# Halving the recurrence block: TD=2 (T=8, ROWS=16, NB=8), a narrower selector build and a rescheduled second-layer matmul sequence

A Trainium2 kernel in raw Bass, reviewed for correctness before it was run.

## The reference

~~~python
import numpy as np
import jax
import jax.numpy as jnp
def _softmax(x, axis=-1):
    return jax.nn.softmax(x, axis=axis)
def _gelu(x):
    return jax.nn.gelu(x, approximate=True)
def _silu(x):
    return jax.nn.silu(x)
def _sigmoid(x):
    return jax.nn.sigmoid(x)
def _layernorm(x, axis=-1, eps=1e-05):
    m = jnp.mean(x, axis=axis, keepdims=True)
    v = jnp.var(x, axis=axis, keepdims=True)
    return (x - m) / jnp.sqrt(v + eps)
def _scatter_add(tgt, idx, src, axis=0):
    return tgt.at[idx].add(src)
def _segment_sum(src, seg, n):
    return jax.ops.segment_sum(src, seg, n)
kernel_name = 'mk_cond_resid_d2_seqx_r4_0dcb30'
def setup_inputs(seed: int=0):
    np.random.seed(seed)
    _w = jnp.asarray
    def _rec_inputs():
        import jax
        import jax.numpy as jnp
        _rk = jax.random.key(seed)
        x = -0.000125 + 0.9999 * jax.random.normal(jax.random.fold_in(_rk, 1), (2, 1024, 256), jnp.float32)
        _lenS = 1024 - jax.random.randint(jax.random.fold_in(_rk, 7), (2,), 0, max(1, 1024 // 4) + 1, jnp.int32)
        _lenS2 = 1024 - jax.random.randint(jax.random.fold_in(_rk, 8), (2,), 0, max(1, 1024 // 4) + 1, jnp.int32)
        cond_1024 = -0.00493535 + 1.00056 * jax.random.normal(jax.random.fold_in(_rk, 11), (2, 256), jnp.float32)
        return (x, cond_1024)
    x, cond_1024 = _rec_inputs()
    def _L0_cond_setup():
        import jax, jax.numpy as jnp
        import numpy as np
        N, T, D, H = (64, 128, 256, 256)
        def lstm_scan(x, h0, Wx, Wh, b):
            xW = jnp.einsum('ntd,dg->ntg', x, Wx) + b
            Hdim = h0.shape[1]
            c0 = jnp.zeros_like(h0)
            def step(carry, xw_t):
                prev_h, prev_c = carry
                a = xw_t + prev_h @ Wh
                i = jax.nn.sigmoid(a[:, :Hdim])
                f = jax.nn.sigmoid(a[:, Hdim:2 * Hdim])
                o = jax.nn.sigmoid(a[:, 2 * Hdim:3 * Hdim])
                g = jnp.tanh(a[:, 3 * Hdim:])
                next_c = f * prev_c + i * g
                next_h = o * jnp.tanh(next_c)
                return ((next_h, next_c), next_h)
            _, hs = jax.lax.scan(step, (h0, c0), jnp.swapaxes(xW, 0, 1))
            return jnp.swapaxes(hs, 0, 1)
        key = jax.random.key(seed)
        k1, k2, k3, k4 = jax.random.split(key, 4)
        x = jax.random.normal(k1, (N, T, D), dtype=jnp.float32)
        h0 = jax.random.normal(k2, (N, H), dtype=jnp.float32)
        Wx = jax.random.normal(k3, (D, 4 * H), dtype=jnp.float32) / np.sqrt(D)
        Wh = jax.random.normal(k4, (H, 4 * H), dtype=jnp.float32) / np.sqrt(H)
        b = jnp.zeros((4 * H,), dtype=jnp.float32)
        return {'x': x, 'h0': h0, 'Wx': Wx, 'Wh': Wh, 'b': b}
    _L0_cond_all = _L0_cond_setup()
    _L0_cond_in = {k: v for k, v in _L0_cond_all.items() if k in ('Wx', 'Wh', 'b')}
    del _L0_cond_all
    def _L1_cond_setup():
        import jax, jax.numpy as jnp
        import numpy as np
        IN_FEATURES = 256
        OUT_FEATURES = 256
        BATCH = 32
        SEQ = 256
        EPS = 1e-08
        key = jax.random.key(seed)
        k1, k2, k3 = jax.random.split(key, 3)
        Efou = jax.random.normal(k1, (BATCH, SEQ, IN_FEATURES), dtype=jnp.float32)
        y = jax.random.normal(k2, (BATCH, IN_FEATURES), dtype=jnp.float32)
        weight = jax.random.normal(k3, (IN_FEATURES, OUT_FEATURES), dtype=jnp.float32)
        return {'Efou': Efou, 'y': y, 'weight': weight}
    _L1_cond_all = _L1_cond_setup()
    _L1_cond_in = {k: v for k, v in _L1_cond_all.items() if k in ('weight',)}
    del _L1_cond_all
    return {'x': x, 'cond_1024': cond_1024, 'L0_cond_Wx': _L0_cond_in['Wx'], 'L0_cond_Wh': _L0_cond_in['Wh'], 'L0_cond_b': _L0_cond_in['b'], 'L1_cond_weight': _L1_cond_in['weight']}
def reference(x, cond_1024, L0_cond_Wx, L0_cond_Wh, L0_cond_b, L1_cond_weight):
    import jax
    import jax.numpy as jnp
    def _L0_cond_ref(x, h0, Wx, Wh, b):
        import jax, jax.numpy as jnp
        import numpy as np
        N, T, D, H = (64, 128, 256, 256)
        def lstm_scan(x, h0, Wx, Wh, b):
            xW = jnp.einsum('ntd,dg->ntg', x, Wx) + b
            Hdim = h0.shape[1]
            c0 = jnp.zeros_like(h0)
            def step(carry, xw_t):
                prev_h, prev_c = carry
                a = xw_t + prev_h @ Wh
                i = jax.nn.sigmoid(a[:, :Hdim])
                f = jax.nn.sigmoid(a[:, Hdim:2 * Hdim])
                o = jax.nn.sigmoid(a[:, 2 * Hdim:3 * Hdim])
                g = jnp.tanh(a[:, 3 * Hdim:])
                next_c = f * prev_c + i * g
                next_h = o * jnp.tanh(next_c)
                return ((next_h, next_c), next_h)
            _, hs = jax.lax.scan(step, (h0, c0), jnp.swapaxes(xW, 0, 1))
            return jnp.swapaxes(hs, 0, 1)
        return lstm_scan(x, h0, Wx, Wh, b)
    def _L1_cond_ref(Efou, y, weight):
        import jax, jax.numpy as jnp
        import numpy as np
        IN_FEATURES = 256
        OUT_FEATURES = 256
        BATCH = 32
        SEQ = 256
        EPS = 1e-08
        scale = 1.0 / np.sqrt(np.float32(weight.shape[0]))
        ys = y * scale
        d = jax.lax.rsqrt(jnp.einsum('bi,io->bo', ys * ys, weight * weight) + EPS)
        out = jnp.einsum('bsi,io->bso', Efou * ys[:, None, :], weight) * d[:, None, :]
        return out
    x = x + _L0_cond_ref(x, cond_1024, L0_cond_Wx, L0_cond_Wh, L0_cond_b)
    x = x + _L1_cond_ref(x, cond_1024, L1_cond_weight)
    return x
_drawn_inputs = setup_inputs
def setup_inputs(seed=0):
    import zlib
    import numpy as np
    out = dict(_drawn_inputs(seed))
    spreads = {'L0_cond_b': (0.0, 0.1)}
    factors = {}
    for name, (base, spread) in spreads.items():
        noise = np.random.default_rng([zlib.crc32(name.encode()), seed]).standard_normal(out[name].shape)
        drawn = base * np.exp(spread * noise) if base else spread * noise
        out[name] = jnp.asarray(drawn.astype(out[name].dtype))
    for name, factor in factors.items():
        out[name] = (out[name] * factor).astype(out[name].dtype)
    return out
~~~

## The kernel before

This version passed the check below.

~~~python
import concourse.bass as bass
from concourse import mybir
from contextlib import ExitStack
P = 128
F32 = mybir.dt.float32
ACT = mybir.ActivationFunctionType
ALU = mybir.AluOpType
def build(nc, x, cond, Wx, Wh, b, w, out):
    B, SEQ, D = x.shape
    K = D // P
    TD = 1
    G = 4
    Q = P // G
    T = Q // B // TD
    ROWS = T * B
    SETS = 2
    NB = 4
    BODY = NB * T
    R = BODY
    NBODY = SEQ // BODY
    I_, F_, O_, G_ = range(G)
    NU, NF = 3 * B, 2 * B
    NT = NU + NF + B
    SEL = ([(3 * bb + 1, G_, bb) for bb in range(B)] + [(3 * bb + 2, I_, bb) for bb in range(B)]
           + [(NU + 2 * bb + 1, F_, bb) for bb in range(B)] + [(NU + NF + bb, O_, bb) for bb in range(B)])
    CW, C0 = 16, 3
    XSTEP = 1
    YSTEPS = list(range(4, 10))
    YDONE = YSTEPS[-1] + 1
    WARM = 2
    XS = 64
    TM = 64
    HC = 2 * K
    ctx = ExitStack()
    with ctx:
        def sb(name, shape):
            return ctx.enter_context(nc.sbuf_tensor(name, shape, F32))
        def sem(name):
            return ctx.enter_context(nc.semaphore(name))
        wx_sb = sb("wx_sb", [P, K, G * D])
        wh_sb = sb("wh_sb", [P, K, G * D])
        bias_sb = sb("bias_sb", [P, G * D])
        ready = sb("ready", [P, HC])
        ones = sb("ones", [P, Q])
        ident = sb("ident", [P, P])
        sel = sb("sel", [P, T, NT])
        xin = sb("xin", [P, D])
        xT = sb("xT", [P, K, SEQ + R, B])
        xblk = sb("xblk", [P, SETS, K, T, B])
        hst = sb("hst", [P, SETS, K, T * (Q + B)])
        xn = sb("xn", [P, K, B, R])
        gates = sb("gates", [P, K, P])
        ucst = sb("ucst", [P, NU])
        cell = sb("cell", [P, K, CW])
        tanhc = sb("tanhc", [P, K, B])
        condT = sb("condT", [P, K, B])
        ysq = sb("ysq", [P, K, B])
        yscale = sb("yscale", [P, K, B])
        w_sb = sb("w_sb", [P, K, D])
        wsq = sb("wsq", [P, K, D])
        dm = sb("dm", [P, B, D])
        wmod = sb("wmod", [P, B, K, D])
        ores = sb("ores", [P, NBODY + 1, D])
        pA = [[ctx.enter_context(nc.psum_tensor(f"pA{s}{j}", [P, 512], F32)) for j in range(K)] for s in range(SETS)]
        pT = [ctx.enter_context(nc.psum_tensor(f"pT{j}", [P, 512], F32)) for j in range(K)]
        pX = [ctx.enter_context(nc.psum_tensor(f"pX{s}", [P, 512], F32)) for s in range(2)]
        s_wx, s_wh, s_b, s_c, s_w, s_out = (sem(n) for n in ("s_wx", "s_wh", "s_b", "s_c", "s_w", "s_out"))
        s_x = sem("s_x")
        s_ms, s_id, s_xT, s_xTc, s_scale, s_setup = (sem(n) for n in ("s_ms", "s_id", "s_xT", "s_xTc", "s_scale", "s_setup"))
        s_xb, s_fill, s_hcopied = (sem(n) for n in ("s_xb", "s_fill", "s_hcopied"))
        s_a = [sem(f"s_a{j}") for j in range(K)]
        s_sa = [sem(f"s_sa{j}") for j in range(K)]
        s_t = [sem(f"s_t{j}") for j in range(K)]
        s_u = [sem(f"s_u{j}") for j in range(K)]
        s_cell = [sem(f"s_cell{j}") for j in range(K)]
        s_kept = [sem(f"s_kept{j}") for j in range(K)]
        s_th = [sem(f"s_th{j}") for j in range(K)]
        s_h = [sem(f"s_h{j}") for j in range(K)]
        s_ysq, s_dmp, s_sqrt, s_dm, s_wm, s_xn, s_y, s_yc, s_yd = (
            sem(n) for n in ("s_ysq", "s_dmp", "s_sqrt", "s_dm", "s_wm", "s_xn", "s_y", "s_yc", "s_yd"))
        block = ctx.enter_context(nc.Block())
        def chunk(q, j):
            return slice(q * D + j * P, q * D + (j + 1) * P)
        def hcols(ls, j):
            blk, t = divmod(ls, T)
            return hst[:, blk % SETS, j, (Q + B) * t:(Q + B) * t + B]
        @block.sync
        def _(sp):
            def load(body):
                for bb in range(B):
                    sp.dma_start(xin[bb * R:(bb + 1) * R, :], x[bb, bass.ds(body * R, R), :]).then_inc(s_x, 16)
            def store(body):
                for bb in range(B):
                    sp.dma_start(out[bb, bass.ds(body * R, R), :],
                                 ores[bb * R:(bb + 1) * R, bass.ds(body + 1, 1), :].rearrange("p o d -> p (o d)")).then_inc(s_out, 16)
            load(0)
            sp.dma_start(w_sb[:, :, :], w.rearrange("(k p) o -> p k o", p=P)).then_inc(s_w, 16)
            sp.dma_start(wx_sb[:, :, :], Wx.rearrange("(k p) g -> p k g", p=P)).then_inc(s_wx, 16)
            for body in (1, 2):
                sp.wait_ge(s_xT, K * body)
                load(body)
            with sp.Fori(1, NBODY - 2) as it:
                sp.wait_ge(s_xT, it * K + 2 * K)
                load(it + 2)
                sp.wait_ge(s_yc, it + 1)
                store(it - 1)
            sp.wait_ge(s_xT, NBODY * K)
            load(NBODY - 1)
            for body in range(NBODY - 3, NBODY):
                sp.wait_ge(s_yc, body + 2)
                store(body)
            sp.wait_ge(s_out, 16 * B * NBODY)
        @block.gpsimd
        def _(pool):
            pool.memset(ident[:, :], 0.0).then_inc(s_ms, 1)
            pool.wait_ge(s_ms, 1)
            pool.affine_select(out=ident[:, :], in_=ident[:, :], compare_op=ALU.not_equal, fill=1.0,
                               base=0, pattern=[[-1, P]], channel_multiplier=1).then_inc(s_id, 1)
            for n in range(HC):
                pool.memset(ready[:, n:n + 1], 0.0).then_inc(s_hcopied, 1)
            pool.wait_ge(s_xTc, K)
            pool.tensor_copy(xblk[:, 0, :, :, :], xT[:, :, 0:T, :]).then_inc(s_xb, 1)
            with pool.Fori(0, NBODY) as it:
                for n in range(NB):
                    st = n % SETS
                    blk = it * NB + n
                    pool.wait_ge(s_fill, blk + 1)
                    pool.wait_ge(s_hcopied, blk * HC + HC)
                    if n == NB - 1:
                        pool.wait_ge(s_xTc, it * K + 2 * K)
                    pool.tensor_copy(xblk[:, 1 - st, :, :, :], xT[:, :, bass.ds((it * NB + (n + 1)) * T, T), :]).then_inc(s_xb, 1)
                    for j in range(K):
                        pool.wait_ge(s_h[j], (it * NB + (n + 1)) * T + 1)
                    if n == 0:
                        pool.wait_ge(s_y, it + 1)
                    for j in range(K):
                        diag = [hst[:, m, j, :].rearrange("p (t c) -> p t c", c=Q + B)[:, :, 0:B] for m in range(SETS)]
                        xnj = xn[:, j, :, n * T:(n + 1) * T].rearrange("p b t -> p t b")
                        pool.tensor_tensor(xnj[:, 0:T - 1, :], xblk[:, st, j, 0:T - 1, :],
                                           diag[st][:, 1:T, :], ALU.add).then_inc(s_hcopied, 1)
                        pool.tensor_tensor(xnj[:, T - 1:T, :], xblk[:, st, j, T - 1:T, :],
                                           diag[1 - st][:, 0:1, :], ALU.add).then_inc(s_hcopied, 1)
        @block.scalar
        def _(act):
            for bb in range(B):
                act.dma_start(condT[:, :, bb], cond[bb, :].rearrange("(k p) -> p k", p=P),
                              allow_slow_non_contiguous=True).then_inc(s_c, 16)
            act.wait_ge(s_setup, 1)
            act.dma_start(bias_sb[0:1, :], b.rearrange("(a n) -> a n", a=1)).then_inc(s_b, 16)
            act.dma_start(wh_sb[:, :, :], Wh.rearrange("(k p) g -> p k g", p=P)).then_inc(s_wh, 16)
            act.wait_ge(s_dmp, 1)
            act.activation(dm[:, :, :], pX[0][:, :].rearrange("p (b d) -> p b d", b=B), ACT.Sqrt).then_inc(s_sqrt, 1)
            def result(slot):
                act.wait_ge(s_y, slot + 1)
                act.activation(ores[:, bass.ds(slot, 1), :].rearrange("p o d -> p (o d)"), pX[0][:, 0:D], ACT.Copy).then_inc(s_yc, 1)
            with act.Fori(0, NBODY) as it:
                i = it * BODY
                for ls in range(BODY):
                    st, t = divmod(ls, T)
                    st %= SETS
                    for j in range(K):
                        act.wait_ge(s_a[j], i + (ls + 1))
                        for lo in range(0, P, TM):
                            act.activation(gates[:, j, lo:lo + TM], pA[st][j][:, lo:lo + TM], ACT.Sigmoid).then_inc(s_sa[j], 1)
                    for j in range(K):
                        act.wait_ge(s_cell[j], i + (ls + 1))
                        act.activation(tanhc[:, j, :], pT[j][:, NT + 1:NT + NF:2], ACT.Tanh, scale=2.0).then_inc(s_th[j], 1)
                    if ls == YDONE:
                        result(it)
            result(NBODY)
        @block.tensor
        def _(pe):
            def transposes(k):
                pe.transpose(pX[1][:, k * P:(k + 1) * P], xin[:, k * P:(k + 1) * P], ident[:, :]).then_inc(s_xT, 1)
            pe.wait_ge(s_id, 1)
            pe.wait_ge(s_x, 16 * B)
            for k in range(K):
                transposes(k)
            pe.wait_ge(s_ysq, 1)
            for bb in range(B):
                for k in range(K):
                    last = pe.matmul(pX[0][:, bb * D:(bb + 1) * D], ysq[:, k, bb:bb + 1].broadcast_to([P, P]), wsq[:, k, :],
                                     start=(k == 0), stop=(k == K - 1))
            last.then_inc(s_dmp, 1)
            def fill(st, j, part):
                for q in range(G):
                    d = pA[st][j][q * Q:(q + 1) * Q, 0:P]
                    if part > 0:
                        d = pA[st][j][q * Q:q * Q + ROWS, 0:P]
                    if part == 0:
                        last = pe.matmul(d, ones[:, :], bias_sb[:, chunk(q, j)], start=True, stop=False, skip_group_check=True)
                    else:
                        last = pe.matmul(d, xblk[:, st, part - 1, :, :], wx_sb[:, part - 1, chunk(q, j)], start=False,
                                         stop=False, skip_group_check=True)
                return last
            FILLS = [(j, part) for j in range(K) for part in range(1 + K)]
            def rec(st, t, j, k, lo=0, hi=P):
                M = B * (t + 1)
                for q in range(G):
                    last = pe.matmul(pA[st][j][q * Q:q * Q + M, lo:hi], hst[:, st, k, Q * t:Q * t + M],
                                     wh_sb[:, k, q * D + j * P + lo:q * D + j * P + hi],
                                     start=False, stop=True, skip_group_check=True)
                return last
            pe.wait_ge(s_scale, 3)
            pe.wait_ge(s_xb, 1)
            for j, part in FILLS:
                last = fill(0, j, part)
            last.then_inc(s_fill, 1)
            LAYER = ([(k, wmod, lo) for k in range(K) for lo in range(0, D, P)] + [(k, ident, k * P) for k in range(K)])
            def layer(n):
                k, what, lo = LAYER[n]
                for bb in range(B):
                    rhs = ident[:, :] if what is ident else wmod[:, bb, k, lo:lo + P]
                    last = pe.matmul(pX[0][bb * R:(bb + 1) * R, lo:lo + P], xn[:, k, bb, :], rhs, start=(n == 0),
                                     stop=(n == len(LAYER) - 1), skip_group_check=True)
                if n == len(LAYER) - 1:
                    last.then_inc(s_y, 1)
            with pe.Fori(0, NBODY) as it:
                i = it * BODY
                for ls in range(BODY):
                    blk, t = divmod(ls, T)
                    st = blk % SETS
                    pe.wait_ge(s_h[0], i + (ls + 1))
                    rec(st, t, 0, 0)
                    rec(st, t, 1, 0, 0, XS)
                    pe.wait_ge(s_h[1], i + (ls + 1))
                    rec(st, t, 0, 1).then_inc(s_a[0], 1)
                    rec(st, t, 1, 0, XS, P)
                    rec(st, t, 1, 1).then_inc(s_a[1], 1)
                    for j in range(K):
                        pe.wait_ge(s_kept[j], i + (ls + 1))
                        for n in range(P // TM):
                            lo = n * TM
                            pe.wait_ge(s_sa[j], (i + ls) * (P // TM) + (n + 1))
                            last = pe.matmul(pT[j][lo:lo + TM, 0:NT], gates[:, j, lo:lo + TM], sel[:, t, :], start=True, stop=True)
                        last.then_inc(s_t[j], 1)
                    work = 0
                    n = t - (T - len(FILLS))
                    if n >= 0:
                        work = 1
                        if n == 0:
                            pe.wait_ge(s_xb, it * NB + (blk + 2))
                        last = fill(1 - st, *FILLS[n])
                        if n == len(FILLS) - 1:
                            last.then_inc(s_fill, 1)
                    if ls == XSTEP:
                        pe.wait_ge(s_x, it * (16 * B) + 2 * 16 * B)
                        for k in range(K):
                            transposes(k)
                    if ls in YSTEPS:
                        work = 1
                        if ls == YSTEPS[0]:
                            pe.wait_ge(s_hcopied, it * (NB * HC) + HC)
                        layer(YSTEPS.index(ls))
                    for _ in range(WARM - work):
                        pe.matmul(pX[0 if ls < YSTEPS[0] else 1][0:Q, 3 * P:4 * P], ones[:, :], wh_sb[:, 0, 0:P], start=True, stop=True)
            pe.wait_ge(s_hcopied, (NBODY * NB + 1) * HC)
            for n in range(len(LAYER)):
                layer(n)
        @block.vector
        def _(dve):
            dve.memset(bias_sb[:, :], 0.0).then_inc(s_setup, 1)
            dve.memset(ones[:, :], 1.0).then_inc(s_scale, 1)
            dve.memset(hst[:, :, :, :], 0.0).then_inc(s_setup, 1)
            dve.memset(sel[:, :, :], 0.0).then_inc(s_setup, 1)
            dve.memset(cell[:, :, :], 0.0).then_inc(s_setup, 1)
            dve.memset(ucst[:, :], 0.0).then_inc(s_setup, 1)
            dve.wait_ge(s_setup, 5)
            dve.memset(ucst[:, 0:NU:3], 1.0)
            dve.memset(ucst[:, 1:NU:3], -0.5).then_inc(s_setup, 1)
            dve.wait_ge(s_id, 1)
            for n, q, bb in SEL:
                dve.tensor_copy(sel[:, :, n], ident[:, q * Q + bb:(q + 1) * Q:B])
            dve.memset(xn[:, :, :, :], 0.0).then_inc(s_setup, 1)
            def untangle(k, row):
                dve.wait_ge(s_xT, row // R * K + K)
                dve.tensor_copy(xT[:, k, bass.ds(row, R), :].rearrange("p t b -> p b t"),
                                pX[1][:, k * P:(k + 1) * P].rearrange("p (b t) -> p b t", b=B)).then_inc(s_xTc, 1)
            for k in range(K):
                untangle(k, 0)
            dve.wait_ge(s_c, 16 * B)
            dve.tensor_scalar(yscale[:, :, :], condT[:, :, :], 1.0 / D ** 0.5, None, ALU.mult).then_inc(s_yd, 1)
            dve.wait_ge(s_yd, 1)
            dve.tensor_tensor(ysq[:, :, :], yscale[:, :, :], yscale[:, :, :], ALU.mult).then_inc(s_yd, 1)
            dve.wait_ge(s_yd, 2)
            dve.wait_ge(s_w, 16)
            dve.tensor_tensor(wsq[:, :, :], w_sb[:, :, :], w_sb[:, :, :], ALU.mult).then_inc(s_ysq, 1)
            dve.wait_ge(s_wx, 16)
            dve.wait_ge(s_wh, 16)
            dve.wait_ge(s_b, 16)
            gsl = slice(G_ * D, (G_ + 1) * D)
            dve.tensor_scalar(bias_sb[:, gsl], bias_sb[:, gsl], 2.0, None, ALU.mult)
            dve.tensor_scalar(wx_sb[:, :, gsl], wx_sb[:, :, gsl], 2.0, None, ALU.mult).then_inc(s_scale, 1)
            dve.tensor_scalar(wh_sb[:, :, gsl], wh_sb[:, :, gsl], 2.0, None, ALU.mult).then_inc(s_scale, 1)
            dve.wait_ge(s_sqrt, 1)
            dve.reciprocal(dm[:, :, :], dm[:, :, :]).then_inc(s_dm, 1)
            dve.wait_ge(s_dm, 1)
            for bb in range(B):
                for k in range(K):
                    dve.scalar_tensor_tensor(out=wmod[:, bb, k, :], in0=w_sb[:, k, :], scalar=yscale[:, k, bb:bb + 1],
                                             in1=dm[:, bb, :], op0=ALU.mult, op1=ALU.mult).then_inc(s_wm, 1)
            dve.wait_ge(s_wm, B * K)
            for j in range(K):
                dve.memset(tanhc[:, j, :], 0.0).then_inc(s_kept[j], 1)
                dve.tensor_copy(hcols(0, j), condT[:, j, :]).then_inc(s_h[j], 1)
            with dve.Fori(0, NBODY) as it:
                i = it * BODY
                for ls in range(BODY):
                    blk, t = divmod(ls, T)
                    if t == T - 1:
                        dve.wait_ge(s_hcopied, it * (NB * HC) + (blk + 1) * HC)
                    for step, j in (("u", 0), ("cell", 0), ("u", 1), ("h", 0), ("cell", 1), ("keep", 0), ("h", 1), ("keep", 1)):
                        if step == "u":
                            dve.wait_ge(s_t[j], i + (ls + 1))
                            dve.tensor_tensor_scan(cell[:, j, C0:C0 + 11:2], pT[j][:, 0:NU], ucst[:, :], 0.0,
                                                   ALU.mult, ALU.add).then_inc(s_u[j], 1)
                        elif step == "cell":
                            dve.wait_ge(s_u[j], i + (ls + 1))
                            dve.tensor_tensor_scan(pT[j][:, NT:NT + NF], pT[j][:, NU:NU + NF],
                                                   cell[:, j, C0 + 1:C0 + 11:3], 0.0, ALU.mult, ALU.add).then_inc(s_cell[j], 1)
                        elif step == "keep":
                            dve.wait_ge(s_cell[j], i + (ls + 1))
                            dve.tensor_copy(cell[:, j, C0 + 1:C0 + 8:6], pT[j][:, NT + 1:NT + NF:2]).then_inc(s_kept[j], 1)
                        else:
                            dve.wait_ge(s_th[j], i + (ls + 1))
                            dve.tensor_tensor(hcols(ls + 1, j), tanhc[:, j, :], pT[j][:, NU + NF:NT], ALU.mult).then_inc(s_h[j], 1)
                    if ls == XSTEP + 1:
                        for k in range(K):
                            untangle(k, (it + 1) * R)
_INS = ['x', 'cond_1024', 'L0_cond_Wx', 'L0_cond_Wh', 'L0_cond_b', 'L1_cond_weight']
_OUTS = [((2, 1024, 256), 'float32')]
def kernel(**inputs):
    import numpy as _np
    import concourse.bacc as _bacc
    from concourse import mybir as _mybir
    from concourse.bass_utils import run_bass_kernel_spmd as _run
    nc = _bacc.Bacc("TRN2", target_bir_lowering=False, num_devices=1)
    arrays, args = {}, []
    for name in _INS:
        a = _np.ascontiguousarray(inputs[name])
        arrays[f"in_{name}_dram"] = a
        args.append(nc.dram_tensor(f"in_{name}_dram", a.shape, _mybir.dt.from_np(a.dtype), kind="ExternalInput").ap())
    for i, (shape, dtype) in enumerate(_OUTS):
        dt = _mybir.dt.from_np(_np.dtype(dtype))
        args.append(nc.dram_tensor(f"out_{i}_dram", shape, dt, kind="ExternalOutput").ap())
    build(nc, *args)
    r = _run(nc, [arrays], core_ids=[0])
    got = tuple(r.results[0][f"out_{i}_dram"] for i in range(len(_OUTS)))
    return got[0]
~~~

## The change

The change shortens each recurrence block from 16 to 8 time steps. The input fill and the accumulating recurrent matmuls then touch at most 16 rows of each 32-row gate group, while a body stays at 64 steps. Eight blocks replace four, and the selector is built from only the `ROWS` live columns of each quadrant. The six second-layer matmul groups move to steps 8, 9, 16, 17, 24 and 25, the first two steps of a block, which the six input fills at t=2..7 leave free.

~~~diff
--- before.py
+++ after.py
@@ -7,15 +7,15 @@
 ALU = mybir.AluOpType
 def build(nc, x, cond, Wx, Wh, b, w, out):
     B, SEQ, D = x.shape
     K = D // P
-    TD = 1
+    TD = 2
     G = 4
     Q = P // G
     T = Q // B // TD
     ROWS = T * B
     SETS = 2
-    NB = 4
+    NB = 8
     BODY = NB * T
     R = BODY
     NBODY = SEQ // BODY
     I_, F_, O_, G_ = range(G)
@@ -24,9 +24,9 @@
     SEL = ([(3 * bb + 1, G_, bb) for bb in range(B)] + [(3 * bb + 2, I_, bb) for bb in range(B)]
            + [(NU + 2 * bb + 1, F_, bb) for bb in range(B)] + [(NU + NF + bb, O_, bb) for bb in range(B)])
     CW, C0 = 16, 3
     XSTEP = 1
-    YSTEPS = list(range(4, 10))
+    YSTEPS = [8, 9, 16, 17, 24, 25]
     YDONE = YSTEPS[-1] + 1
     WARM = 2
     XS = 64
     TM = 64
@@ -269,9 +269,9 @@
             dve.memset(ucst[:, 0:NU:3], 1.0)
             dve.memset(ucst[:, 1:NU:3], -0.5).then_inc(s_setup, 1)
             dve.wait_ge(s_id, 1)
             for n, q, bb in SEL:
-                dve.tensor_copy(sel[:, :, n], ident[:, q * Q + bb:(q + 1) * Q:B])
+                dve.tensor_copy(sel[:, :, n], ident[:, q * Q + bb:q * Q + ROWS:B])
             dve.memset(xn[:, :, :, :], 0.0).then_inc(s_setup, 1)
             def untangle(k, row):
                 dve.wait_ge(s_xT, row // R * K + K)
                 dve.tensor_copy(xT[:, k, bass.ds(row, R), :].rearrange("p t b -> p b t"),
~~~

## The check

The check is the build for the chip, then a run in the instruction-level simulator with its race detector on. The run must end, and the outputs must be finite and agree with the reference within bounds. The ways it can end:

A. it passes
B. a data race: two accesses to the same memory (SBUF, PSUM or DRAM) that nothing orders, a PSUM bank conflict among them
C. a semaphore race: a wait that different increments can meet, or an increment or clear that is not ordered with a wait and can change what the wait sees
D. deadlock or hang: instructions wait on each other for ever, whether the build finds the cycle, the simulator stops, or the run times out
E. NaN or inf turns up in an output or on the way
F. wrong values: finite, but they differ from the reference by more than the check allows
G. a read of memory that was never written or still holds another tile's data, or an access out of bounds
H. the build refuses the kernel: no space, an operand or instruction that the hardware rules do not allow, or a check of the builder such as low-precision accumulation
I. the chip stops the program with an error

## The review, before the run

**Sizes.** B=2, K=2, Q=32, T=8, ROWS=16, NB=8, BODY=R=64, NBODY=16, HC=4. `FILLS` and `LAYER` each have 6 entries.

**Shapes, safe.**
- `ident[:, q * Q + bb:q * Q + ROWS:B]` gives 8 columns, matching `sel[:, :, n]` with T=8. The old bound would have given 16.
- The `fill` operand `xblk[:, st, part - 1, :, :]` has 16 columns, matching output rows `q * Q:q * Q + ROWS`.
- Part 0 still writes all 32 rows with `start=True`. Rows 16..31 therefore hold finite bias, and zeros in `sel` discard them.
- The `rec` window `Q*t : Q*t+2(t+1)` holds only the h at column 34t, and the rest is zero. The previous h lies below 32t for t<17.
- The last `xT` read ends at row 1032, inside 1088.
- NB is even, so the set parity carries over the body edge.

**PSUM, safe.** Eight banks are used, as before. `fill(1 - st, ...)` now starts at t=2. PE has already waited on `s_sa` for the last step of the previous block, so ACT has finished with `pA[1-st]`. Warm-up matmuls use `pX[0]` for ls<8 and `pX[1]` afterwards, later than the untangle at ls=2. `result` reads at ls=26, after `s_y`.

**hst reuse, safe as a hazard.** At t=T-1 of block g, DVE waits for `s_hcopied` ≥ 4(g+1). That means Pool has finished block g-1 before set (g+1)%2 is overwritten.

**Least trusted: `s_y` against Pool's block 0.** Pool protects `xn` with `if n == 0: pool.wait_ge(s_y, it + 1)`. The only increment of `s_y` inside the loop comes from `layer(5)`, which runs at `YSTEPS[-1]`.

Before the change that was ls=9, inside block 0 (ls 0..15). Pool's wait was met without Pool having to reach block 1. Now it is ls=25, inside block 3, while Pool still holds in block 0.

Body 0, with numbers:
- Pool's initial copy makes `s_xb`=1. Block n=0 finds `s_fill`≥1 and `s_hcopied`≥4, copies `xblk[:, 1]` and makes `s_xb`=2.
- Pool then waits for `s_h[j]` ≥ 9, which DVE reaches after ls=7. Next it waits for `s_y` ≥ 1, and `s_y` is 0.
- PE at ls=2 (blk 0) needs `s_xb` ≥ 2 and passes. At ls=8 it needs `s_hcopied` ≥ 4, met by the `ready` memsets. `layer(0)` and `layer(1)` run at ls=8 and 9.
- PE at ls=10 (blk=1, t=2, n=0) executes `pe.wait_ge(s_xb, it * NB + (blk + 2))`, which is `s_xb` ≥ 3. The third increment is Pool's copy in block n=1, which comes after its `s_y` wait in program order.
- PE therefore never reaches ls=16, 17, 24 or 25, and `s_y` stays 0. PE waits for Pool and Pool waits for PE.

A second cycle stands behind the first. DVE at ls=15 waits for `s_hcopied` ≥ 8, which needs Pool's block-0 additions. PE at ls=16 needs `s_h[0]` ≥ 17, which needs DVE's ls=15.

No other engine breaks the cycle. ACT and DVE run through ls=10, then wait on `s_a` and `s_t`. SP waits on `s_xT` and `s_yc`.

One remedy is to land the final layer before ls=10 of a body with T=8; another would have Pool run the next `xblk` copies ahead of its `s_y` wait, and then DVE's `s_hcopied` bound must be relaxed too.

**Earlier failures.** Up to ls=10 every executed access has the same ordering as before, only at other steps. No unwritten byte is read, and no operand breaks a size or partition rule. The stop should come before any output is judged.

**Chances.** A 2%, B 1%, C 1%, D 93%, E 0%, F 1%, G 1%, H 1%, I 0%.

Forecast: D

## The result

The version deadlocked.

~~~text
DeadlockException: Deadlock detected!
simulate(): machine quiescent with 43 timeline(s) still parked — deadlock:
  core 0 I-1700: parked on DeviceAcquire { device: Engine { engine: PE, component: WAIT_STAGE }, role: OTHER, parts: DeviceParts { mask: 65535, mode: 0 } }
  core 0 I-1700: parked on SemWait { wait: SyncWait { sync_type: semaphore, id: 113, ant_name: Some("s_xb"), wait_mode: sem_ge_reg, wait_value: None, wait_reg: Some("PE_tmp_1697") }, receive_overhead_ns: 29 }
  core 0 I-1701: parked on DeviceAcquire { device: Engine { engine: PE, component: WAIT_STAGE }, role: OTHER, parts: DeviceParts { mask: 65535, mode: 0 } }
  core 0 I-1702: parked on DeviceAcquire { device: Engine { engine: PE, component: WAIT_STAGE }, role: OTHER, parts: DeviceParts { mask: 65535, mode: 0 } }
  core 0 I-1703: parked on DeviceAcquire { device: Engine { engine: PE, component: WAIT_STAGE }, role: OTHER, parts: DeviceParts { mask: 65535, mode: 0 } }
  core 0 I-1704: parked on DeviceAcquire { device: Engine { engine: PE, component: WAIT_STAGE }, role: OTHER, parts: DeviceParts { mask: 65535, mode: 0 } }
  core 0 I-1706: parked on DeviceAcquire { device: Engine { engine: PE, component: WAIT_STAGE }, role: OTHER, parts: DeviceParts { mask: 65535, mode: 0 } }
  core 0 I-174: parked on SemWait { wait: SyncWait { sync_type: semaphore, id: 138, ant_name: Some("s_y"), wait_mode: sem_ge_reg, wait_value: None, wait_reg: Some("Pool_tmp_171") }, receive_overhead_ns: 35 }
  core 0 I-175: parked on DeviceAcquire { device: Engine { engine: Pool, component: WAIT_STAGE }, role: OTHER, parts: DeviceParts { mask: 65535, mode: 0 } }
  core 0 I-176: parked on DeviceAcquire { device: Engine { engine: Pool, component: WAIT_STAGE }, role: OTHER, parts: DeviceParts { mask: 65535, mode: 0 } }
  core 0 I-177: parked on DeviceAcquire { device: Engine { engine: Pool, component: WAIT_STAGE }, role: OTHER, parts: DeviceParts { mask: 65535, mode: 0 } }
  core 0 I-179: parked on DeviceAcquire { device: Engine { engine: Pool, component: WAIT_STAGE }, role: OTHER, parts: DeviceParts { mask: 65535, mode: 0 } }
  core 0 I-4380: parked on SemWait { wait: SyncWait { sync_type: semaphore, id: 120, ant_name: Some("s_t0"), wait_mode: sem_ge_reg, wait_value: None, wait_reg: Some("DVE_tmp_4377") }, receive_overhead_ns: 7 }
  core 0 I-4382: parked on DeviceAcquire { device: Engine { engine: DVE, component: WAIT_STAGE }, role: OTHER, parts: DeviceParts { mask: 65535, mode: 0 } }
  core 0 I-4384: parked on DeviceAcquire { device: Engine { engine: DVE, component: WAIT_STAGE }, role: OTHER, parts: DeviceParts { mask: 65535, mode: 0 } }
[cut]
~~~

## The repair

A later version passed the same check. Against the failing version:

~~~diff
--- before.py
+++ after.py
@@ -25,7 +25,7 @@
            + [(NU + 2 * bb + 1, F_, bb) for bb in range(B)] + [(NU + NF + bb, O_, bb) for bb in range(B)])
     CW, C0 = 16, 3
     XSTEP = 1
-    YSTEPS = [8, 9, 16, 17, 24, 25]
+    YSTEPS = list(range(2, 8))
     YDONE = YSTEPS[-1] + 1
     WARM = 2
     XS = 64
@@ -248,7 +248,7 @@
                         for k in range(K):
                             transposes(k)
                     if ls in YSTEPS:
-                        work = 1
+                        work += 1
                         if ls == YSTEPS[0]:
                             pe.wait_ge(s_hcopied, it * (NB * HC) + HC)
                         layer(YSTEPS.index(ls))
~~~

## Which parts matter

Each of these was run through the same check:

- only the part of the repair at lines 28 to 28 (from `YSTEPS = [8, 9, 16, 17, 24, 25]`) of the failing version: failed with a data race ("PsumBankConflict: PSUM bank conflict (core 0): DVE READ(pX1) and the earlier PE WRITE(pX1) both use PSUM bank 7, partitions 0-31, and nothing orders them: the earlier instruction is PE instruction #115 and engine DVE is only synchronized with PE instructions through #108. Two engines may not access one 2048-byte PSUM bank within the same 32-partition quadrant at the same time, reads included and whether or not their bytes overlap (here partitions 0-31 on PE and 0-127 on DVE): the bank is one single-ported RAM per partition and the hardware does not arbit")
- only the part of the repair at lines 251 to 251 (from `work = 1`) of the failing version: deadlocked, as before

## Why

**Cause.** The fault is `YSTEPS = [8, 9, 16, 17, 24, 25]` combined with T=8. The only in-loop increment of `s_y` comes from the last `layer` call, now at ls=25, in block 3 of a body. Two older lines assume it comes much earlier.

- Pool, in block n=0, does these in code order: the `xblk` copy that increments `s_xb`, the `s_h` waits, then `pe`-fed `pool.wait_ge(s_y, it + 1)`, then the additions into `xn`. Only after that does it reach block n=1 and its copy.
- PE, at ls=10 (blk=1, t=2, n=0), executes `pe.wait_ge(s_xb, it * NB + (blk + 2))`. In code order this comes before the layer calls at ls=16, 17, 24 and 25.

**Counts in body 0.** Pool's copy before the loop makes `s_xb` 1, and its block-0 copy makes it 2. PE passes at ls=2, which needs 2. Pool's `s_h` wait for 9 is met by the initial copy plus steps 0 to 7. Pool then needs `s_y` ≥ 1.

PE runs `layer(0)` and `layer(1)` at ls=8 and 9, then needs `s_xb` ≥ 3 at ls=10. The third increment lies behind Pool's `s_y` wait, and the `s_y` increment lies behind PE's `s_xb` wait.

The tool shows both: I-1700 on PE parked on `s_xb`, and I-174 on Pool parked on `s_y`. DVE is parked on `s_t0`, which fits: PE's `s_t` increments for ls=10 precede its wait, so DVE finishes step 10 and finds none for step 11.

Before the change T was 16 and the last layer ran at ls=9. That was inside block 0 and ahead of the first fill of block 1, so the same waits closed.

**The repair.** `YSTEPS = list(range(2, 8))` removes the cycle. The last layer runs at ls=7, still in block 0. PE's only earlier `s_xb` demand in the body is block 0's, which Pool meets before its `s_y` wait. This is a cure, since the order of increments changes and no wait is dropped.

`work += 1` has no part in the deadlock: alone, it deadlocked as before. At the failing version's layer steps t is 0 or 1, no fill runs, and `work` is 1 either way.

It is needed because of the new `YSTEPS`. Warm-up matmuls go to `pX[1]` once ls reaches `YSTEPS[0]`, now 2. At ls=2 DVE's `untangle` reads `pX[1]`. With `work = 1`, a step holding both a fill and a layer still issues one warm-up.

Counting PE's transposes and matmuls confirms which write it is:

- Setup issues 30.
- ls=0 issues 26, reaching 56.
- ls=1 issues 28, reaching 84.
- The 24 recurrent and selector matmuls of ls=2 end at 108, the second `s_t` increment.
- Four fill matmuls and two layer matmuls follow, so #115 is the warm-up at ls=2 of body 0.

Its partitions 0-31 match `[0:Q`. With `work += 1`, steps 2 to 7 issue no warm-ups. The next one into `pX[1]` is at ls=8, after PE's `s_h` wait has covered the untangle.

**Not settled.** The isolated `YSTEPS` run stopped on the bank conflict, so it does not by itself show the rest of the loop finishing; the full repair does. Keeping the old `range(4, 10)` would also put `s_y` before ls=10 and the first `pX[1]` warm-up after the untangle, so it may have sufficed (not run). The `sel` slice and the sizes remain in the passing version. The slice has nothing to do with the deadlock, and T=8 does not deadlock by itself, without the failing `YSTEPS`.

## On a chip

The fault would hang a chip as well, since the cycle lies in the program order of two engine streams and no timing opens it. This rests on the code, and on the Trainium skill's "Debugging Trainium Hangs", which lists an unsatisfiable set of semaphore waits as a cause of kernel hangs and says an execute that outlives its timeout is reported as a timeout or as status 1204.

## The review in hindsight

The review was right, and the deciding step was to place Pool's `pool.wait_ge(s_y, it + 1)` and PE's `s_xb` wait at ls=10 in the order of their own streams, then count `s_xb` to 2. The tool named the same two semaphores on the same two engines. Its remark that DVE would run through ls=10 and then wait on `s_t` also matches.

One flaw lies in the suggested remedies. As part of the second one it says "DVE's `s_hcopied` bound must be relaxed too". The review's own paragraph on `hst` had just shown that this wait keeps DVE from overwriting a set that Pool has yet to read. With two sets, relaxing it far enough for DVE to let PE reach ls=25 would trade the hang for a hazard (not run).

Its first remedy, landing the final layer before ls=10, is what the repair does. It is not enough for every choice of steps: the run with only `YSTEPS` repaired hit a bank conflict. The review had already noted that warm-ups switch to `pX[1]` at ls=8, which is the failing version's first layer step, and that the untangle comes at ls=2.

## What to carry to other kernels

When a block length or a step schedule changes, locate each in-loop increment again in its engine's program order, and check that no wait ahead of it depends on work that the consumer does only after receiving it. Count the semaphore at the first trip where the two streams meet. Then look for other code keyed to the same schedule constant: here the first layer step also chose the PSUM bank of the warm-up matmuls, and the run with `YSTEPS` repaired but not the `work` line produced a bank conflict.
